# A change to a kernel

A Trainium2 kernel in Tile. Each change is traced through the code before it is run; then its result is given, and at the end why.

## The inputs

From the reference program:

~~~python
kernel_name = 'mk_adj_resnorm_d1_adj_256_054488'
def setup_inputs(seed: int = 0):
    np.random.seed(seed)
    _w = jnp.asarray
    def _rec_inputs():
        import jax
        import jax.numpy as jnp
        _gk = jax.random.key(seed)
        x = -7.109e-05 + 0.9999 * jax.random.normal(jax.random.fold_in(_gk, 1), (8, 2048, 256), jnp.float32)
        _a = jax.random.bernoulli(jax.random.fold_in(_gk, 2), 0.00390625, (2048, 2048))
        _a = jnp.logical_or(_a, jnp.swapaxes(_a, -1, -2))
        _a = jnp.logical_or(_a, jnp.eye(2048, dtype=bool))
        adj = _a.astype(jnp.int32)
        return x, adj
    x, adj = _rec_inputs()
    def _L0_gnn_setup():
        import jax, jax.numpy as jnp
        import numpy as np
        EPS = 1e-05
        def _layernorm(x, g, b):
            mu = jnp.mean(x, axis=-1, keepdims=True)
            var = jnp.mean(jnp.square(x - mu), axis=-1, keepdims=True)
            return (x - mu) * jax.lax.rsqrt(var + EPS) * g + b
        key = jax.random.key(seed)
        ks = jax.random.split(key, 8)
        F, N, C, H = (4096, 64, 256, 8)
        x = jax.random.normal(ks[0], (F, N, C), dtype=jnp.float32)
        adj = jax.random.randint(ks[1], (N, N), 0, 2, dtype=jnp.int32)
        adj = jnp.maximum(adj, jnp.eye(N, dtype=jnp.int32))
        s = 1.0 / np.sqrt(C)
        w_qkv = jax.random.normal(ks[2], (C, 3 * C), dtype=jnp.float32) * s
        w1 = jax.random.normal(ks[3], (C, C), dtype=jnp.float32) * s
        b1 = jnp.zeros((C,), dtype=jnp.float32)
        w2 = jax.random.normal(ks[4], (C, C), dtype=jnp.float32) * s
        b2 = jnp.zeros((C,), dtype=jnp.float32)
        ln1_g = jnp.ones((C,), jnp.float32)
        ln1_b = jnp.zeros((C,), jnp.float32)
        ln2_g = jnp.ones((C,), jnp.float32)
        ln2_b = jnp.zeros((C,), jnp.float32)
        return {'x': x, 'adj': adj, 'w_qkv': w_qkv, 'ln1_g': ln1_g, 'ln1_b': ln1_b, 'ln2_g': ln2_g, 'ln2_b': ln2_b, 'w1': w1, 'b1': b1, 'w2': w2, 'b2': b2}
    _L0_gnn_all = _L0_gnn_setup()
    _L0_gnn_in = {k: v for k, v in _L0_gnn_all.items() if k in ('w_qkv', 'ln1_g', 'ln1_b', 'ln2_g', 'ln2_b', 'w1', 'b1', 'w2', 'b2', )}
    del _L0_gnn_all
    return {
        "x": x,
        "adj": adj,
        "L0_gnn_w_qkv": _L0_gnn_in["w_qkv"],
        "L0_gnn_ln1_g": _L0_gnn_in["ln1_g"],
        "L0_gnn_ln1_b": _L0_gnn_in["ln1_b"],
        "L0_gnn_ln2_g": _L0_gnn_in["ln2_g"],
        "L0_gnn_ln2_b": _L0_gnn_in["ln2_b"],
        "L0_gnn_w1": _L0_gnn_in["w1"],
        "L0_gnn_b1": _L0_gnn_in["b1"],
        "L0_gnn_w2": _L0_gnn_in["w2"],
        "L0_gnn_b2": _L0_gnn_in["b2"],
    }
~~~

## The kernel

This version passes the check below.

~~~python
import math
from collections import deque
from contextlib import ExitStack
import concourse.bass as bass
import concourse.tile as tile
from concourse import mybir
from concourse._compat import with_exitstack
from concourse.masks import make_identity
F32 = mybir.dt.float32
BF16 = mybir.dt.bfloat16
I32 = mybir.dt.int32
I8 = mybir.dt.int8
F8 = mybir.dt.float8e5
AF = mybir.ActivationFunctionType
ALU = mybir.AluOpType
AX = mybir.AxisListType
P = 128
H = 8
D = 32
CH = 512
EPS = 1e-5
SUM_MIN = 1e-25
SUM_MAX = 1e19
BANK, MORE, WAIT, TURNED, ROOM, INPUTS = -1, -2, -3, -4, -5, -10
STEP, UNIT, TURN, KEPT = 2200, 1024, 1400, 2200
MASKED = -57344.0
CODE = -5.0
BIG = 2.0 ** 64
LOWEST = -3.0e38
def stats(nc, small, t, mhalf):
    st = small.tile([P, nc.vector.BN_STATS_DIM], F32, name="st")
    nc.vector.bn_stats(st, t)
    mv = small.tile([P, nc.vector.BN_AGGR_DIM], F32, name="mv")
    nc.vector.bn_aggr(mv, st)
    rs = small.tile([P, 1], F32, name="rs")
    nc.gpsimd.tensor_scalar(rs, mv[:, 1:2], EPS, 1.0, op0=ALU.add, op1=ALU.mult)
    nc.gpsimd.tensor_tensor(rs, rs, mhalf, ALU.pow)
    return mv, rs
def in_columns(nc, out, lhsT, rhs, start, stop):
    for r in range(0, P, D):
        nc.tensor.matmul(out[r:r + D], lhsT[:, r:r + D], rhs, start=start, stop=stop)
def normalize(nc, dst, t, mv, rs):
    nc.vector.tensor_scalar(dst, t, mv[:, 0:1], rs, op0=ALU.subtract, op1=ALU.mult)
@with_exitstack
def fast_path(ctx, tc, cst, x, adj, out, RS):
    nc = tc.nc
    F, N, C = x.shape
    NCK, TPC, MB = N // CH, CH // P, N // P
    LD = 3
    dp = ctx.enter_context(tc.tile_pool(name="dp", bufs=1, space=bass.MemoryType.DRAM))
    mkp = ctx.enter_context(tc.tile_pool(name="mkp", bufs=MB // 2 + 1))
    ld = ctx.enter_context(tc.tile_pool(name="ld", bufs=LD))
    kp = ctx.enter_context(tc.tile_pool(name="kp", bufs=3 * NCK))
    qp = ctx.enter_context(tc.tile_pool(name="qp", bufs=6))
    vp = ctx.enter_context(tc.tile_pool(name="vp", bufs=3 * NCK))
    pp = ctx.enter_context(tc.tile_pool(name="pp", bufs=11))
    work = ctx.enter_context(tc.tile_pool(name="work", bufs=1))
    yp = ctx.enter_context(tc.tile_pool(name="yp", bufs=2))
    op = ctx.enter_context(tc.tile_pool(name="op", bufs=1))
    small = ctx.enter_context(tc.tile_pool(name="small", bufs=4))
    ps_s = [ctx.enter_context(tc.tile_pool(name=f"ps_s{i}", bufs=1, space=bass.MemoryType.PSUM)) for i in range(3)]
    ps_x = [ctx.enter_context(tc.tile_pool(name=f"ps_x{i}", bufs=1, space=bass.MemoryType.PSUM)) for i in range(2)]
    ctx.enter_context(tc.manual_schedule())
    ident, identb, wqkv, w1s, w2s = cst["ident"], cst["identb"], cst["wqkv"], cst["w1s"], cst["w2s"]
    state = {"pair": 0, "side": None, "turn": 0, "turned": False, "holder": None, "tails": 0, "credit": 0}
    def columns(out, lhsT, rhs, start, stop):
        state["credit"] -= 4 * out.shape[-1]
        in_columns(nc, out, lhsT, rhs, start, stop)
    def transposes(ps, src, ident=ident):
        state["credit"] -= TURN
        for j, s in enumerate(src):
            nc.tensor.transpose(ps[:, j * P:(j + 1) * P], s, ident)
    def score_pair():
        i = state["pair"]
        state["pair"] = (i + 1) % 3
        return ps_s[i].tile([P, 2, CH], F32, name=f"s{i}")
    def bank(dt=F32):
        shape = [P, CH] if dt == F32 else [P, 2, CH]
        if state["side"] is not None:
            i = 1 - state["side"]
            return ps_x[i].tile(shape, dt, name=f"x{i}")
        i = state["turn"]
        state["turn"] = (i + 1) % 5
        pool = ps_s[i] if i < 3 else ps_x[i - 3]
        return pool.tile(shape, dt, name=f"s{i}" if i < 3 else f"x{i - 3}")
    live = [None] * LD
    def take(shape, dt):
        live.pop(0)
        live.append(ld.tile(shape, dt, name="in"))
        return live[-1]
    def give(t):
        live[:] = [None if u is t else u for u in live]
    MD = dp.tile([NCK, MB // 2, P, 2 * CH // 4], I32, name="md")
    MK = {}
    def words(mask):
        return mask.rearrange("p b q -> p (b q)").bitcast(I32)
    def mask_piece(t, qc, k):
        MK[t, qc, k] = mkp.tile([P, 2, CH], F8, name="mask")
        return MK[t, qc, k]
    def mask_blocks(qc, mc, cv, to=None):
        for half in range(2):
            yield BANK
            ps = bank(BF16)
            for r in range(2):
                for j in range(TPC):
                    rr = 2 * half + r
                    nc.tensor.transpose(ps[:, r, j * P:(j + 1) * P], cv[:, j, rr * P:(rr + 1) * P], identb)
            k = 2 * mc + half
            m = to[half] if to else mask_piece(0, qc, k)
            if half:
                nc.vector.tensor_tensor(m, ps, cst["ones"][:, 0:1, None].to_broadcast([P, 2, CH]), ALU.min, saturate=False)
            else:
                nc.scalar.copy(m.bitcast(I8), ps)
            nc.sync.dma_start(MD[qc, k], words(m))
    def load_mask(f, qc, k):
        nc.sync.dma_start(words(mask_piece(f, qc, k)), MD[qc, k])
    QT, KT, V, XT = {}, {}, {}, {}
    XD = [dp.tile([NCK, P, 2, CH], F32, name=f"xd{f}") for f in range(F)]
    def queries(f, c, xT):
        for g in range(2):
            yield from channels(QT, qp, "qT", (f, c, g), xT, g * P)
    def turn_rows(xc, xT):
        for a in range(2):
            yield BANK
            ps = bank()
            transposes(ps, [xc[:, j, a * P:(a + 1) * P] for j in range(TPC)])
            nc.scalar.copy(xT[:, a, :], ps)
    def turn(f, c):
        yield INPUTS - 2
        xc, xT = take([P, TPC, C], F32), take([P, 2, CH], F32)
        nc.sync.dma_start(xc, x[f, c * CH:(c + 1) * CH, :].rearrange("(j p) c -> p j c", p=P))
        yield 5
        yield from turn_rows(xc, xT)
        give(xc)
        yield 1
        nc.sync.dma_start(XD[f][c], xT)
        XT[f, c] = xT
        give(xT)
    def channels(store, pool, name, key, xT, k0):
        yield BANK
        ps = bank()
        for a in range(2):
            if a:
                yield MORE
            columns(ps, wqkv[:, a, k0:k0 + P], xT[:, a, :], start=(a == 0), stop=(a == 1))
        store[key] = pool.tile([P, CH], F32, name=name)
        nc.scalar.copy(store[key], ps)
    def reload(f, c):
        while (f, c) not in XT:
            yield 1
        yield INPUTS - 1
        xT = take([P, 2, CH], F32)
        nc.sync.dma_start(xT, XD[f][c])
        yield 5
        return xT
    def project(f, c, g, xT=None):
        if xT is None:
            xT = yield from reload(f, c)
            while len(KT) < (2 * f + g) * NCK + c:
                yield 1
        yield from channels(KT, kp, "kT", (f, c, g), xT, C + g * P)
        yield BANK
        ps = bank()
        for j in range(TPC):
            if j:
                yield MORE
            for a in range(2):
                columns(ps[:, j * P:(j + 1) * P], xT[:, a, j * P:(j + 1) * P],
                        wqkv[:, a, 2 * C + g * P:2 * C + (g + 1) * P], start=(a == 0), stop=(a == 1))
        v = vp.tile([P, TPC, P], F32, name="v")
        nc.scalar.copy(v, ps.rearrange("p (j c) -> p j c", c=P))
        V[f, c, g] = v
        give(xT)
    PT, O, OT, RC = {}, {}, {}, {}
    def scores(item):
        f, qc, g, mb = item
        pt = PT[item] = pp.tile([P, 4, CH], F32, name="p")
        ps2 = [score_pair() for _ in range(2)]
        for half in (1, 0):
            for j in range(2):
                r = D * (2 * half + j)
                nc.tensor.matmul(ps2[half][:, j, :], KT[f, mb // TPC, g][r:r + D, (mb % TPC) * P:(mb % TPC + 1) * P],
                                 QT[f, qc, g][r:r + D, :], start=True, stop=True)
        for half, ps in enumerate(ps2):
            nc.vector.tensor_tensor(pt[:, 2 * half:2 * half + 2, :], ps,
                                    MK[f, qc, mb // 2][:, mb % 2, None, :].to_broadcast([P, 2, CH]), ALU.add)
    def exponentials(item):
        nc.scalar.activation(PT[item], PT[item], AF.Exp, scale=1.0 / math.sqrt(D))
    LAST = MB - 1
    def values(item):
        f, qc, g, mb = item
        grp = (f, qc, g)
        if mb == 0:
            i = state["side"]
            O[grp] = ps_x[i].tile([P, CH], F32, name=f"x{i}")
        for h in range(4):
            r = D * h
            nc.tensor.matmul(O[grp][r:r + D, :], V[f, mb // TPC, g][:, mb % TPC, r:r + D], PT[item][:, h, :],
                             start=(mb == 0), stop=(mb == LAST))
        if mb == LAST:
            OT[grp] = op.tile([P, CH], F32, name=f"oT{g}")
            nc.scalar.copy(OT[grp], O.pop(grp))
    POOLED = (0, 3, 6, 8, 11, 13, 15)
    MOVED = ((2, 5, 9, 12), (1, 4, 7, 10, 14))
    ENDED = (13, 15)
    SUM = 4
    def add_up(item):
        f, qc, g, mb = item
        for chain in MOVED:
            if mb in chain[1:]:
                nc.gpsimd.dma_start(PT[f, qc, g, chain[0]], PT.pop(item), accum_op=ALU.add)
        if mb in POOLED[1:] and not ((f, qc, g) == items[-1][:3] and mb in ENDED):
            first = PT[f, qc, g, POOLED[0]]
            nc.gpsimd.tensor_tensor(first, first, PT.pop(item), ALU.add)
    def norm(t):
        mv = small.tile([P, TPC, nc.vector.BN_AGGR_DIM], F32, name="mv")
        for j in range(TPC):
            st = small.tile([P, nc.vector.BN_STATS_DIM], F32, name="st")
            nc.vector.bn_stats(st, t[:, j, :])
            nc.vector.bn_aggr(mv[:, j, :], st)
            yield 1
        rs = small.tile([P, TPC], F32, name="rs")
        nc.gpsimd.tensor_scalar(rs, mv[:, :, 1], EPS, 1.0, op0=ALU.add, op1=ALU.mult)
        nc.gpsimd.tensor_tensor(rs, rs, cst["mhalf"], ALU.pow)
        nb = small.tile([P, TPC], F32, name="nb")
        nc.gpsimd.tensor_tensor(nb, mv[:, :, 0], rs, ALU.mult)
        nc.gpsimd.tensor_scalar(nb, nb, -1.0, 1.0, op0=ALU.mult, op1=ALU.mult)
        yield 2
        for j in range(TPC):
            nc.scalar.activation(t[:, j, :], t[:, j, :], AF.Identity, bias=nb[:, j:j + 1], scale=rs[:, j:j + 1])
            yield 1
    def rows(v):
        return v[:, None, :].to_broadcast([P, TPC, C])
    def denominator(f, qc, g, ready):
        grp = (f, qc, g)
        terms = [PT.pop((f, qc, g, chain[0])) for chain in MOVED + (POOLED,)]
        if (f, qc, g) == items[-1][:3]:
            terms[2:2] = [PT.pop((f, qc, g, b)) for b in ENDED]
        yield BANK
        ps = bank()
        for n, term in enumerate(terms):
            if n:
                yield MORE
            while n == len(terms) - 1 and state["now"] < ready:
                yield WAIT
            state["credit"] -= 4 * CH
            for h in range(4):
                r = D * h
                nc.tensor.matmul(ps[r:r + D, :], cst["ones"], term[:, h, :], start=(n == 0), stop=(n == len(terms) - 1))
        dT = op.tile([P, CH], F32, name="dT")
        nc.scalar.copy(dT, ps)
        yield 1
        yield BANK
        ps = bank()
        transposes(ps, [dT[:, j::TPC] for j in range(TPC)])
        if g == 0:
            RC[f, qc] = op.tile([P, TPC, H], F32, name="rc")
        rc = RC[f, qc]
        den = ps.rearrange("p (j c) -> p j c", c=P)[:, :, ::D]
        nc.vector.reciprocal(rc[:, :, 4 * g:4 * g + 4], den)
        nc.vector.tensor_tensor(RS[:, 0], RS[:, 0], den, ALU.add)
        nc.vector.tensor_tensor(RS[:, 1], RS[:, 1], den, ALU.min)
        if g == 1:
            begin = items.index((f, qc, g, LAST)) + SUM + 2
            start(begin, outcome(f, qc) if (f, qc) != (F - 1, NCK - 1) else finish(f, qc), begin)
    def outcome(f, qc):
        yield ROOM
        state["tails"] += 1
        xin = x[f, qc * CH:(qc + 1) * CH, :].rearrange("(p j) c -> p j c", p=P)
        y = yp.tile([P, TPC, C], F32, name="y")
        yield from divide(f, qc, y)
        nc.gpsimd.dma_start(y, xin, accum_op=ALU.add)
        begin = items.index((f, qc, 1, LAST)) + SUM + 2
        start(begin + 10, tail(f, qc, y, xin), begin + 26)
    def divide(f, qc, y):
        rc = RC.pop((f, qc))
        for gg in range(2):
            oT = OT.pop((f, qc, gg))
            yield BANK
            ps = bank()
            transposes(ps, [oT[:, j::TPC] for j in range(TPC)])
            nc.vector.tensor_tensor(y[:, :, gg * P:(gg + 1) * P].rearrange("p j (h d) -> p j h d", d=D),
                                    ps.rearrange("p (j h d) -> p j h d", h=4, d=D),
                                    rc[:, :, 4 * gg:4 * gg + 4, None].to_broadcast([P, TPC, 4, D]), ALU.mult)
    def tail(f, qc, y, xin):
        yield from norm(y)
        yield from feed_forward(y)
        yield 1
        z = y
        yield from norm(z)
        nc.gpsimd.tensor_tensor(z, z, rows(cst["g2r"]), ALU.mult)
        yield 1
        nc.gpsimd.tensor_tensor(z, z, rows(cst["be2r"]), ALU.add)
        yield 1
        nc.gpsimd.dma_start(z, xin, accum_op=ALU.add)
        yield 7
        yield from norm(z)
        nc.sync.dma_start(out[f, qc * CH:(qc + 1) * CH, :].rearrange("(p j) c -> p j c", p=P), z)
        state["tails"] -= 1
    def norm_halves(t):
        both = []
        for h in range(0, TPC, 2):
            mv = small.tile([P, 2, nc.vector.BN_AGGR_DIM], F32, name="mv")
            for j in range(2):
                st = small.tile([P, nc.vector.BN_STATS_DIM], F32, name="st")
                nc.vector.bn_stats(st, t[:, h + j, :])
                nc.vector.bn_aggr(mv[:, j, :], st)
            rs = small.tile([P, 2], F32, name="rs")
            nc.gpsimd.tensor_scalar(rs, mv[:, :, 1], EPS, 1.0, op0=ALU.add, op1=ALU.mult)
            nc.gpsimd.tensor_tensor(rs, rs, cst["mhalf"][:, 0:2], ALU.pow)
            nb = small.tile([P, 2], F32, name="nb")
            nc.vector.scalar_tensor_tensor(nb, mv[:, :, 0], -1.0, rs, op0=ALU.mult, op1=ALU.mult)
            both.append((h, rs, nb))
        for h, rs, nb in both:
            for j in range(2):
                nc.scalar.activation(t[:, h + j, :], t[:, h + j, :], AF.Identity, bias=nb[:, j:j + 1], scale=rs[:, j:j + 1])
    def finish(f, qc):
        y = yp.tile([P, TPC, C], F32, name="y")
        xr, xb = state["rows"], take([P, TPC, C], F32)
        yield from divide(f, qc, y)
        nc.vector.tensor_tensor(y, y, xr, ALU.add)
        norm_halves(y)
        nc.vector.tensor_tensor(xb, xr, rows(cst["be2r"]), ALU.add)
        yield from feed_forward(y)
        z = y
        norm_halves(z)
        for h in range(0, TPC, 2):
            nc.vector.tensor_tensor(z[:, h:h + 2], z[:, h:h + 2], rows(cst["g2r"])[:, h:h + 2], ALU.mult)
            nc.vector.tensor_tensor(z[:, h:h + 2], z[:, h:h + 2], xb[:, h:h + 2], ALU.add)
        norm_halves(z)
        dst = out[f, qc * CH:(qc + 1) * CH, :].rearrange("(p j) c -> p j c", p=P)
        for h in range(0, TPC, 2):
            nc.sync.dma_start(dst[:, h:h + 2], z[:, h:h + 2])
    def feed_forward(y):
        yield TURNED
        state["turned"] = True
        yT = work.tile([P, 2, CH], F32, name="turned")
        for a in range(2):
            yield BANK
            ps = bank()
            transposes(ps, [y[:, j, a * P:(a + 1) * P] for j in range(TPC)])
            nc.scalar.activation(yT[:, a, :], ps, AF.Identity, bias=cst["be1c"][:, a:a + 1], scale=cst["g1c"][:, a:a + 1])
        yield 1
        nc.gpsimd.tensor_tensor(y, y, rows(cst["g1r"]), ALU.mult)
        yield 1
        nc.gpsimd.tensor_tensor(y, y, rows(cst["be1b2r"]), ALU.add)
        hT = work.tile([P, 2, CH], F32, name="hT")
        for d in range(2):
            yield BANK
            ps = bank()
            for a in range(2):
                if a:
                    yield MORE
                columns(ps, w1s[:, a, d * P:(d + 1) * P], yT[:, a, :], start=(a == 0), stop=(a == 1))
            nc.scalar.activation(hT[:, d, :], ps, AF.Relu, bias=cst["b1s"][:, d:d + 1], scale=1.0)
        state["turned"] = False
        yield 1
        z = y
        for jj in range(0, TPC, 2):
            yield BANK
            ps = bank()
            for j in range(jj, jj + 2):
                if j > jj:
                    yield MORE
                for d in range(2):
                    columns(ps[:, (j - jj) * C:(j - jj + 1) * C], hT[:, d, j * P:(j + 1) * P], w2s[:, d, :],
                            start=(d == 0), stop=(d == 1))
            nc.vector.tensor_tensor(z[:, jj:jj + 2, :], ps.rearrange("p (b c) -> p b c", c=C), z[:, jj:jj + 2, :], ALU.add)
    fill = []
    def start(t, gen, due):
        fill.append([t, gen, 1, due])
        fill.sort(key=lambda e: e[3])
    def resume(e, t):
        e[2] = next(e[1], None)
        state["holder"] = e if e[2] in (MORE, WAIT) else None if state["holder"] is e else state["holder"]
        if e[2] is None:
            fill.remove(e)
        elif e[2] > 0:
            e[0] = t + e[2]
    def advance(t, finish=False):
        state["credit"] = min(max(state["credit"], 0) + STEP, KEPT)
        state["now"] = t
        free = not state["holder"]
        def more():
            if state["holder"] and state["holder"][2] == WAIT:
                return False
            due = [e[3] for e in fill if e[2] == BANK and e[0] <= t or e is state["holder"]]
            return finish or state["credit"] >= UNIT or min(due) <= t
        if state["holder"]:
            resume(state["holder"], t)
            while state["holder"] and more():
                resume(state["holder"], t)
        inputs = True
        for e in list(fill):
            while e[2] is not None and e[0] <= t and e is not state["holder"]:
                if e[2] == BANK:
                    if not free or not more():
                        break
                    free = False
                elif e[2] < INPUTS:
                    inputs = inputs and not any(u is not None for u in live[:INPUTS - e[2]])
                    if not inputs:
                        break
                elif e[2] == TURNED and state["turned"] or e[2] == ROOM and state["tails"] == 2:
                    break
                resume(e, t)
            while e is state["holder"] and more():
                resume(e, t)
    items = [(f, qc, g, mb) for f in range(F) for qc in range(NCK) for g in range(2) for mb in range(MB)]
    LEAD = 2
    FRAME = 2 * NCK * MB
    def ask(f, c):
        xT = yield from reload(f, c)
        yield from queries(f, c, xT)
        give(xT)
    NEXT = {1: [(turn, 0)], 2: [(ask, 1)], 20: [(turn, 1)], 34: [(ask, 2)], 40: [(project, 0, 0)], 50: [(turn, 2)],
            60: [(project, 1, 0)], 66: [(ask, 0), (ask, 3)], 72: [(turn, 3)], 80: [(project, 2, 0)], 92: [(project, 3, 0)],
            100: [(project, 0, 1)], 104: [(project, 1, 1)], 108: [(project, 2, 1)], 112: [(project, 3, 1)]}
    def begin():
        todo = deque((qc, c) for qc in range(NCK) for c in range(NCK))
        rows, cols = [], deque()
        def fetch():
            if todo:
                qc, c = todo.popleft()
                t = pp.tile([P, 4, CH], F32, name="p").bitcast(I32)
                nc.sync.dma_start(t, adj[qc * CH:(qc + 1) * CH, c * CH:(c + 1) * CH].rearrange("(j p) m -> p j m", p=P))
                cols.append((qc, c, t))
        for c in range(NCK):
            rows.append(pp.tile([P, 4, CH], F32, name="p"))
            xc = rows[c][:, 0:2, :].rearrange("p a (b c) -> p (a b) c", c=C)
            nc.sync.dma_start(xc, x[0, c * CH:(c + 1) * CH, :].rearrange("(j p) c -> p j c", p=P))
            fetch()
        fetch()
        while cols:
            qc, c, col = cols.popleft()
            if c % 2 == 0:
                two = pp.tile([P, 4, CH], F32, name="p").rearrange("p a q -> p (a q)").bitcast(BF16)
            cv = two[:, c % 2 * TPC * CH:(c % 2 + 1) * TPC * CH].rearrange("p (j m) -> p j m", m=CH)
            for half, what in enumerate((CODE, MASKED)):
                part = slice(half * 2 * P, (half + 1) * 2 * P)
                nc.vector.tensor_scalar(cv[:, :, part], col[:, :, part], 0.0, what, op0=ALU.is_le, op1=ALU.mult)
            fetch()
            xT = rows[c][:, 2:4, :]
            if qc == 0:
                yield from turn_rows(rows[c][:, 0:2, :].rearrange("p a (b c) -> p (a b) c", c=C), xT)
                nc.sync.dma_start(XD[0][c], xT)
                XT[0, c] = xT
                if c == 0:
                    yield from queries(0, 0, xT)
                yield from project(0, c, 0, xT)
            elif qc == 1:
                yield from project(0, c, 1, xT)
            if qc and c % 2 == 0:
                out4 = take([P, 4, 2, CH], F8)
                give(out4)
            yield from mask_blocks(qc, c, cv, [out4[:, c % 2 * 2 + i] for i in range(2)] if qc else None)
            if (qc, c) == (1, NCK - 1):
                for k in range(LEAD):
                    scores(items[k])
                exponentials(items[0])
    for _ in begin():
        pass
    state["side"] = 0
    for t, (f, qc, g, mb) in enumerate(items):
        if g == 1 and mb % 2 and (f + 1 < F or qc + 1 < NCK):
            load_mask(f + (qc + 1) // NCK, (qc + 1) % NCK, mb // 2)
        for what, *which in NEXT.get(t % FRAME, []):
            to = f if what is ask and which[0] else f + 1
            if to < F:
                at = (0, 0, 0) if what is turn else (which[0], 0, 0) if what is ask else (0, which[1], which[0] * TPC)
                start(t, what(to, *which), t + 3 * MB if what is turn else items.index((to, *at)) - LEAD - 1)
        if t == len(items) - MB // 2:
            state["rows"] = take([P, TPC, C], F32)
            nc.sync.dma_start(state["rows"], x[f, qc * CH:(qc + 1) * CH, :].rearrange("(p j) c -> p j c", p=P))
        if t:
            advance(t)
        if t + 1 < len(items):
            exponentials(items[t + 1])
        if t + LEAD < len(items):
            nf, _, ng, nmb = items[t + LEAD]
            t0 = t
            while (nf, nmb // TPC, ng) not in V:
                advance(t0, finish=True)
                t0 += 1
            scores(items[t + LEAD])
        values(items[t])
        add_up(items[t])
        if mb == LAST:
            start(t + 3, denominator(f, qc, g, t + SUM), t + SUM + 4)
    t = len(items)
    state["side"] = None
    while fill:
        t += 1
        advance(t, finish=True)
@with_exitstack
def general_path(ctx, tc, cst, x, adj, out):
    nc = tc.nc
    F, N, C = x.shape
    NT, NCK, TPC = N // P, N // CH, CH // P
    keep = ctx.enter_context(tc.tile_pool(name="gkeep", bufs=1))
    wk = ctx.enter_context(tc.tile_pool(name="gwork", bufs=1))
    small = ctx.enter_context(tc.tile_pool(name="gsmall", bufs=2))
    psp = ctx.enter_context(tc.tile_pool(name="gps", bufs=2, space=bass.MemoryType.PSUM))
    ident = cst["ident"]
    wqkv, w1s, w2s = cst["wqkv"], cst["w1s"], cst["w2s"]
    qsel = keep.tile([P, 2], F32, name="qsel")
    for i in range(4):
        for par in range(2):
            nc.gpsimd.memset(qsel[i * D:(i + 1) * D, par:par + 1], 1.0 / math.sqrt(D) / BIG if i % 2 == par else 0.0)
    KT = keep.tile([P, 2, N], F32, name="gk")
    QT = keep.tile([P, 2, N], F32, name="gq")
    V = keep.tile([P, NT, C], F32, name="gv")
    with tc.For_i(0, F, 1) as f:
        for c in range(NCK):
            xc = wk.tile([P, TPC, C], F32, name="gx")
            nc.sync.dma_start(xc, x[bass.ds(f, 1), c * CH:(c + 1) * CH, :].rearrange("o (j p) c -> p (o j) c", p=P))
            xT = wk.tile([P, 2, CH], F32, name="gxT")
            ps = psp.tile([P, 2, CH], F32, name="g")
            for a in range(2):
                for j in range(TPC):
                    nc.tensor.transpose(ps[:, a, j * P:(j + 1) * P], xc[:, j, a * P:(a + 1) * P], ident)
            nc.scalar.copy(xT, ps)
            for dst, k0 in ((KT, C), (QT, 0)):
                ps = psp.tile([P, 2, CH], F32, name="g")
                for g in range(2):
                    for a in range(2):
                        nc.tensor.matmul(ps[:, g, :], wqkv[:, a, k0 + g * P:k0 + (g + 1) * P], xT[:, a, :],
                                         start=(a == 0), stop=(a == 1))
                nc.scalar.copy(dst[:, :, c * CH:(c + 1) * CH], ps)
            ps = psp.tile([P, 2, CH], F32, name="g")
            psv = ps.rearrange("p a (b c) -> p (a b) c", c=C)
            for j in range(TPC):
                for a in range(2):
                    nc.tensor.matmul(psv[:, j, :], xT[:, a, j * P:(j + 1) * P], wqkv[:, a, 2 * C:],
                                     start=(a == 0), stop=(a == 1))
            nc.scalar.copy(V[:, c * TPC:(c + 1) * TPC, :], psv)
        with tc.For_i(0, N, P) as n0:
            xs = wk.tile([P, C], F32, name="gxs")
            nc.sync.dma_start(xs, x[bass.ds(f, 1), bass.ds(n0, P), :].rearrange("o p c -> p (o c)"))
            ai = wk.tile([P, N], I32, name="gai")
            nc.sync.dma_start(ai, adj[bass.ds(n0, P), :])
            adjs = wk.tile([P, N], F32, name="gadj")
            nc.vector.tensor_scalar(adjs, ai, 0.0, -1.0, op0=ALU.is_le, op1=ALU.mult)
            q = wk.tile([P, 2, P], F32, name="gqn")
            nc.vector.tensor_copy(q, QT[:, :, bass.ds(n0, P)])
            qz = wk.tile([P, 2, 2, P], F32, name="gqz")
            for par in range(2):
                nc.vector.tensor_scalar(qz[:, :, par, :], q, qsel[:, par:par + 1], None, op0=ALU.mult)
            y = wk.tile([P, C], F32, name="gy")
            for h in range(H):
                g, i = divmod(h, 4)
                j, par = divmod(i, 2)
                sm = wk.tile([P, N], F32, name="gsm")
                mx = small.tile([P, NCK], F32, name="gmx")
                for mc in range(NCK):
                    ps = psp.tile([P, CH], F32, name="g")
                    nc.tensor.matmul(ps, qz[64 * j:64 * j + 64, g, par, :],
                                     KT[64 * j:64 * j + 64, g, mc * CH:(mc + 1) * CH], start=True, stop=True)
                    nc.vector.tensor_tensor_reduce(
                        out=sm[:, mc * CH:(mc + 1) * CH], in0=ps, in1=adjs[:, mc * CH:(mc + 1) * CH], scale=BIG,
                        scalar=LOWEST, op0=ALU.add, op1=ALU.max, accum_out=mx[:, mc:mc + 1])
                nb = small.tile([P, 1], F32, name="gnb")
                nc.vector.tensor_reduce(nb, mx, AX.X, ALU.max, negate=True)
                sums = small.tile([P, 1], F32, name="gsum")
                nc.scalar.activation(sm, sm, AF.Exp, bias=nb, scale=1.0, accum_out=sums)
                rsum = small.tile([P, 1], F32, name="grs")
                nc.vector.reciprocal(rsum, sums)
                o = psp.tile([P, D], F32, name="go")
                for mc in range(NCK):
                    pt = psp.tile([P, TPC, P], F32, name="g")
                    for r in range(TPC):
                        nc.tensor.transpose(pt[:, r, :], sm[:, mc * CH + r * P:mc * CH + (r + 1) * P], ident)
                    pts = wk.tile([P, TPC, P], F32, name="gpt")
                    nc.scalar.copy(pts, pt)
                    for r in range(TPC):
                        m = mc * TPC + r
                        nc.tensor.matmul(o, pts[:, r, :], V[:, m, h * D:(h + 1) * D], start=(m == 0), stop=(m == NT - 1))
                nc.vector.tensor_scalar(y[:, h * D:(h + 1) * D], o, rsum, None, op0=ALU.mult)
            nc.vector.tensor_tensor(y, y, xs, ALU.add)
            mv, rs = stats(nc, small, y, cst["mhalf"][:, 0:1])
            normalize(nc, y, y, mv, rs)
            nc.vector.tensor_tensor(y, y, cst["g1r"], ALU.mult)
            nc.vector.tensor_tensor(y, y, cst["be1r"], ALU.add)
            py = psp.tile([P, 2, P], F32, name="g")
            for a in range(2):
                nc.tensor.transpose(py[:, a, :], y[:, a * P:(a + 1) * P], ident)
            yT = wk.tile([P, 2, P], F32, name="gyT")
            nc.scalar.copy(yT, py)
            ph = psp.tile([P, 2, P], F32, name="g")
            for d in range(2):
                for a in range(2):
                    nc.tensor.matmul(ph[:, d, :], w1s[:, a, d * P:(d + 1) * P], yT[:, a, :], start=(a == 0), stop=(a == 1))
            hT = wk.tile([P, 2, P], F32, name="ghT")
            for d in range(2):
                nc.scalar.activation(hT[:, d, :], ph[:, d, :], AF.Relu, bias=cst["b1s"][:, d:d + 1], scale=1.0)
            pf = psp.tile([P, C], F32, name="g")
            for d in range(2):
                nc.tensor.matmul(pf, hT[:, d, :], w2s[:, d, :], start=(d == 0), stop=(d == 1))
            z = wk.tile([P, C], F32, name="gz")
            nc.vector.tensor_tensor(z, pf, y, ALU.add)
            nc.vector.tensor_tensor(z, z, cst["b2r"], ALU.add)
            mv, rs = stats(nc, small, z, cst["mhalf"][:, 0:1])
            normalize(nc, z, z, mv, rs)
            nc.vector.tensor_tensor(z, z, cst["g2r"], ALU.mult)
            nc.vector.tensor_tensor(z, z, cst["be2r"], ALU.add)
            nc.vector.tensor_tensor(z, z, xs, ALU.add)
            mv, rs = stats(nc, small, z, cst["mhalf"][:, 0:1])
            normalize(nc, z, z, mv, rs)
            nc.sync.dma_start(out[bass.ds(f, 1), bass.ds(n0, P), :].rearrange("o p c -> p (o c)"), z)
@with_exitstack
def kernel_body(
    ctx: ExitStack,
    tc: tile.TileContext,
    x: bass.AP,
    adj: bass.AP,
    w_qkv: bass.AP,
    ln1_g: bass.AP,
    ln1_b: bass.AP,
    ln2_g: bass.AP,
    ln2_b: bass.AP,
    w1: bass.AP,
    b1: bass.AP,
    w2: bass.AP,
    b2: bass.AP,
    out: bass.AP,
):
    nc = tc.nc
    F, N, C = x.shape
    assert C == H * D == 2 * P and N % CH == 0
    NCK, TPC = N // CH, CH // P
    const = ctx.enter_context(tc.tile_pool(name="const", bufs=1))
    cst = {}
    def weight(name, src):
        t = cst[name] = const.tile([P, 2, src.shape[1]], F32, name=name)
        nc.scalar.dma_start(t, src.rearrange("(a p) k -> p a k", p=P))
    def row_of(pool, name, v):
        t = cst[name] = pool.tile([P, C], F32, name=name)
        nc.gpsimd.dma_start(t, bass.AP(tensor=v.tensor, offset=v.offset, ap=[[0, P], [1, C]]))
    def cols_of(name, v):
        t = cst[name] = const.tile([P, 2], F32, name=name)
        nc.gpsimd.dma_start(t, v.rearrange("(a p) -> p a", p=P))
    weight("wqkv", w_qkv)
    weight("w1s", w1)
    weight("w2s", w2)
    cols_of("b1s", b1)
    cols_of("g1c", ln1_g)
    cols_of("be1c", ln1_b)
    for name, v in (("g1r", ln1_g), ("g2r", ln2_g), ("be2r", ln2_b), ("be1b2r", ln1_b)):
        row_of(const, name, v)
    with tc.tile_pool(name="tmp", bufs=1) as tmp:
        row_of(tmp, "b2r", b2)
        nc.gpsimd.tensor_tensor(cst["be1b2r"], cst["be1b2r"], cst.pop("b2r"), ALU.add)
    cst["ident"] = const.tile([P, P], F32, name="ident")
    make_identity(nc, cst["ident"])
    cst["identb"] = const.tile([P, P], BF16, name="identb")
    nc.vector.tensor_copy(cst["identb"], cst["ident"])
    cst["ones"] = const.tile([P, D], F32, name="ones")
    nc.gpsimd.memset(cst["ones"], 1.0)
    cst["mhalf"] = const.tile([P, TPC], F32, name="mhalf")
    nc.gpsimd.memset(cst["mhalf"], -0.5)
    RS = const.tile([P, 2, TPC, H // 2], F32, name="RS")
    nc.gpsimd.memset(RS[:, 0], 0.0)
    nc.gpsimd.memset(RS[:, 1], 1.0)
    fast_path(tc, cst, x, adj, out, RS)
    with tc.tile_pool(name="gd", bufs=1) as gd, \
            tc.tile_pool(name="gdp", bufs=1, space=bass.MemoryType.PSUM) as gdp:
        ok = gd.tile([P, 2], F32, name="ok")
        nc.vector.tensor_reduce(ok[:, 0:1], RS[:, 0].rearrange("p a b -> p (a b)"), AX.X, ALU.add)
        nc.vector.tensor_reduce(ok[:, 1:2], RS[:, 1].rearrange("p a b -> p (a b)"), AX.X, ALU.min)
        nc.vector.tensor_scalar(ok[:, 0:1], ok[:, 0:1], SUM_MAX, None, op0=ALU.is_le)
        nc.vector.tensor_scalar(ok[:, 1:2], ok[:, 1:2], SUM_MIN, None, op0=ALU.is_ge)
        ps = gdp.tile([2, 1], F32, name="okp")
        nc.tensor.matmul(ps, ok, cst["ones"][:, 0:1], start=True, stop=True)
        n_ok = gd.tile([2, 1], F32, name="nok")
        nc.vector.tensor_copy(n_ok, ps)
        ps1 = gdp.tile([1, 1], F32, name="okq")
        nc.tensor.matmul(ps1, n_ok, cst["ones"][0:2, 0:1], start=True, stop=True)
        bad = gd.tile([1, 1], I32, name="bad")
        nc.vector.tensor_scalar(bad, ps1, 2.0 * P, None, op0=ALU.is_lt)
        flag = nc.values_load(bad[0:1, 0:1], min_val=0, max_val=1)
    with tc.If(flag > 0):
        with tc.tile_pool(name="grow", bufs=1) as grow:
            row_of(grow, "be1r", ln1_b)
            row_of(grow, "b2r", b2)
            general_path(tc, cst, x, adj, out)
_PRE = "L0_gnn_"
_INS = ["x", "adj"] + [_PRE + n for n in ("w_qkv", "ln1_g", "ln1_b", "ln2_g", "ln2_b", "w1", "b1", "w2", "b2")]
_OUTS = [((8, 2048, 256), "float32")]
def kernel(**inputs):
    import numpy as _np
    import concourse.bacc as _bacc
    import concourse.tile as _tile
    from concourse import mybir as _mybir
    from concourse.bass_utils import run_bass_kernel_spmd as _run
    nc = _bacc.Bacc("TRN2", target_bir_lowering=False, num_devices=1)
    arrays, args = {}, []
    for name in _INS:
        a = _np.ascontiguousarray(inputs[name])
        arrays[f"in_{name}_dram"] = a
        args.append(nc.dram_tensor(f"in_{name}_dram", a.shape, _mybir.dt.from_np(a.dtype), kind="ExternalInput").ap())
    for i, (shape, dtype) in enumerate(_OUTS):
        dt = _mybir.dt.from_np(_np.dtype(dtype))
        args.append(nc.dram_tensor(f"out_{i}_dram", shape, dt, kind="ExternalOutput").ap())
    with _tile.TileContext(nc) as tc:
        kernel_body(tc, *args)
    r = _run(nc, [arrays], core_ids=[0])
    return r.results[0]["out_0_dram"]
~~~

## The check

Each version is built for the chip and then run in the instruction-level simulator with its race detector on. The run must end, and the outputs must be finite and agree with the reference within bounds. A version can fail by a data race, a semaphore race, a deadlock, NaN or inf, wrong values, a read of memory that it has not written, or a refusal by the build. The simulator fills memory that was never written with NaN and refuses most reads of bytes that still belong to an earlier tile. Tile gives a tile its slot at its first write; tiles of one tag take their slots in the order in which the code first writes them, while other ready work may be reordered; a deadlock over slots is found when the kernel is built. The race detector takes semaphore waits and drains, with what follows from them, as order. Queue order serves between TensorE's matmuls and transposes, except in the row-tile case below; on another engine it does not order a compute instruction's write after an earlier compute instruction's read, whatever the distance. It also counts as data races, when nothing orders them, two engines on one PSUM bank and 32-partition quadrant, reads included; two matmuls from different row tiles of one tiling mode into one bank and quadrant; and two Pool instructions in which different Q7 cores both read or both write the same 16 partitions, the cores being counted from each operand's start partition. A wait on an engine's compute instruction covers its earlier compute instructions. Most reads of SBUF or PSUM bytes last written under another tensor's name are refused, padding included.

## Change 1, to the kernel above

~~~diff
--- before.py
+++ after.py
@@ -50,10 +50,10 @@
     dp = ctx.enter_context(tc.tile_pool(name="dp", bufs=1, space=bass.MemoryType.DRAM))
     mkp = ctx.enter_context(tc.tile_pool(name="mkp", bufs=MB // 2 + 1))
     ld = ctx.enter_context(tc.tile_pool(name="ld", bufs=LD))
-    kp = ctx.enter_context(tc.tile_pool(name="kp", bufs=3 * NCK))
-    qp = ctx.enter_context(tc.tile_pool(name="qp", bufs=6))
-    vp = ctx.enter_context(tc.tile_pool(name="vp", bufs=3 * NCK))
-    pp = ctx.enter_context(tc.tile_pool(name="pp", bufs=11))
+    kp = ctx.enter_context(tc.tile_pool(name="kp", bufs=3 * NCK - 1))
+    qp = ctx.enter_context(tc.tile_pool(name="qp", bufs=4))
+    vp = ctx.enter_context(tc.tile_pool(name="vp", bufs=3 * NCK - 1))
+    pp = ctx.enter_context(tc.tile_pool(name="pp", bufs=12))
     work = ctx.enter_context(tc.tile_pool(name="work", bufs=1))
     yp = ctx.enter_context(tc.tile_pool(name="yp", bufs=2))
     op = ctx.enter_context(tc.tile_pool(name="op", bufs=1))
@@ -414,8 +414,8 @@
         yield from queries(f, c, xT)
         give(xT)
     NEXT = {1: [(turn, 0)], 2: [(ask, 1)], 20: [(turn, 1)], 34: [(ask, 2)], 40: [(project, 0, 0)], 50: [(turn, 2)],
-            60: [(project, 1, 0)], 66: [(ask, 0), (ask, 3)], 72: [(turn, 3)], 80: [(project, 2, 0)], 92: [(project, 3, 0)],
-            100: [(project, 0, 1)], 104: [(project, 1, 1)], 108: [(project, 2, 1)], 112: [(project, 3, 1)]}
+            60: [(project, 1, 0)], 66: [(ask, 0), (ask, 3)], 72: [(turn, 3)], 80: [(project, 2, 0)], 100: [(project, 3, 0)],
+            104: [(project, 0, 1)], 108: [(project, 1, 1)], 112: [(project, 2, 1)], 116: [(project, 3, 1)]}
     def begin():
         todo = deque((qc, c) for qc in range(NCK) for c in range(NCK))
         rows, cols = [], deque()
~~~

### Trace

1. The diff, hunk by hunk.
- `kp` tag "kT" goes from 12 slots to 11, each [P,512] F32, 2 KiB per partition.
- `qp` tag "qT" goes from 6 slots to 4, 2 KiB each.
- `vp` tag "v" goes from 12 slots to 11, 2 KiB each.
- `pp` tag "p" goes from 11 slots to 12, each [P,4,512] F32, 8 KiB.
- `NEXT`: project (3,0) moves from 92 to 100, and the four g=1 projects move to 104, 108, 112, 116. The entry `66: [(ask, 0), (ask, 3)]` is unchanged.

2. Space: kp −2, qp −4, vp −2, pp +8 KiB. The sum is 0, so the SBUF total does not grow. No operand, shape or PSUM bank changes.

3. K and V. A frame is 128 items. K and V tiles have index 8f+4g+c. With 11 slots, 8 are held by frame f, and (f+1, 0..2, 0) take the three spares. Project (3,0) needs the slot of (f,0,0), last read by `values` at item 96+3=99. It starts at t=100, after `values(items[99])` was written. Project (0,1) at 104 needs (f,1,0), last at 103; (1,1) at 108 needs 107; (2,1) at 112 needs 111; (3,1) at 116 needs (f,0,1), last at 112+3=115. All close by one step, and `reload` adds `yield 5`.

4. Are late K and V ready for their scores? `while (nf, nmb // TPC, ng) not in V` finishes the fill before `scores`, and KT is stored before V in `project`. The first (f+1,·,1) score is issued at 142 of the frame count, well after 116. Closed.

5. pp with 12 slots: one more slot loosens its waits only. `begin` takes tiles in the same order. Closed.

6. Q with 4 slots: who holds them in frame 0? `queries(0,0)` writes tiles 0,1; ask 1 writes 2,3; ask 2 at 34 writes 4,5 over 0,1. Scores for item 31 were issued at t=29, so that is safe. At 66, `fill.sort(key=lambda e: e[3])` puts ask 3 (due 96−3=93) before ask 0 of f=1 (due 128−3=125). Ask 3 writes 6,7 over 2,3; QT(0,1,1) was last read by scores of item 63 at t=61. Safe.

7. Ask 0 of f=1 then writes tiles 8,9, which need the slots of QT(0,2,0) and QT(0,2,1). The last reads are scores of item 79 (written at t=77) and of item 95 (written at t=93). When is `nc.scalar.copy(store[key], ps)` for tile 9 written? Nothing in `ask` looks at QT.

8. Timing by hand. At 66 the inputs in `live` should allow ask 3 and ask 0 to take theirs beside project (1,0); after `yield 5` both wait for a bank at 71. Ahead of them are the end of the first tail, the denominator started at 66, and the `outcome` of qc=1 from 69 with two transposes. That reaches about 73. A `channels` bank costs 2×2048 against a credit of 2200 per step, hence two steps: ask 3 takes about 74 to 77, ask 0 about 78 to 81. `turn` 3 at 72 needs two free inputs and cannot go ahead while those are held. The second tail starts at 79 and spends about ten steps in `norm`; the next denominator starts at 82. Tile 8 falls near 79, after 77. Tile 9 falls near 81, some twelve steps before the scores at 93.

9. Can ScalarE wait there until item 95 is scored? `manual_schedule` is taken to keep the written order, and the Trainium skill says ScalarE's queue is strict FIFO. The copy for tile 9 precedes `exponentials(items[82])` and later ones. `values(82)` on TensorE waits for that exponential, and stands before `scores(items[95])` on the same in-order matmul stream. So the copy waits for scores 95, these stand behind values 82, and values 82 waits for the exponential behind the copy. A cycle. The copy would need to slip to about t=92 to escape it: at 92, exp(92) is already written and scores 95 precede values 93.

10. Could the credit delay it that far? `max(state["credit"], 0) + STEP` forgets debt, so work goes on each step; the estimate has about ten steps of slack. Frames 1 to 6 repeat the pattern with the same request at 66. With the earlier six slots tiles 8,9 would reuse 2,3, free since t=61.

11. Weighing: K, V, pp and space close. The four Q slots do not fit ask 0 at 66, since qc=2 and qc=3 of frame f hold all four. The forecast is a slot deadlock, found when the kernel is built, with no earlier fault ahead of it.

Verdict before the run: it deadlocks (chance of passing: 5 in 100).

### Result

The version deadlocked.

~~~text
DeadlockException: Deadlock detected!
Tile qT_2714 (needed by I-2715, InstTensorCopy from kernel.py::147) is waiting for a slot of tag 'qT' (without tag= or offset=, a tile's tag is its name) of pool 'qp' (bufs=4); all of that tag's slots are held by qT_1864, qT_2585, qT_2628, qT_2671.
Tile x1_2740 (needed by I-2741, InstMatmult from kernel.py::41) is waiting for a slot of tag 'x1' (without tag= or offset=, a tile's tag is its name) of pool 'ps_x1' (bufs=1); all of that tag's slots are held by x1_2690.
Tile mask_2855 (needed by I-2856, InstDMACopy from kernel.py::116) is waiting for a slot of tag 'mask' (without tag= or offset=, a tile's tag is its name) of pool 'mkp' (bufs=9); all of that tag's slots are held by mask_2055, mask_2103, mask_2146, mask_2192, mask_2238, mask_2280, mask_2322, mask_2760, mask_2807.
If the tiles on a line above must be live at the same time, raise bufs= for their tag or give some of them another tag.
  line 704, in kernel: with _tile.TileContext(nc) as tc:
~~~

## Trying a fix

Steps 7 and 9 found this. qT_2714 is tile 9, waiting at `nc.scalar.copy(store[key], ps)`; by write order the holders qT_1864, qT_2585, qT_2628 and qT_2671 are tiles 5 to 8. A repair must start ask 0 late enough that its copies follow scores of item 95.

~~~diff
--- before.py
+++ after.py
@@ -415,5 +415,5 @@
         give(xT)
     NEXT = {1: [(turn, 0)], 2: [(ask, 1)], 20: [(turn, 1)], 34: [(ask, 2)], 40: [(project, 0, 0)], 50: [(turn, 2)],
-            60: [(project, 1, 0)], 66: [(ask, 0), (ask, 3)], 72: [(turn, 3)], 80: [(project, 2, 0)], 100: [(project, 3, 0)],
+            60: [(project, 1, 0)], 66: [(ask, 3)], 72: [(turn, 3)], 80: [(project, 2, 0)], 92: [(ask, 0)], 100: [(project, 3, 0)],
             104: [(project, 0, 1)], 108: [(project, 1, 1)], 112: [(project, 2, 1)], 116: [(project, 3, 1)]}
     def begin():
~~~

Started at 92, ask 0 reaches its first bank no earlier than 97 because of `yield 5`, while scores of item 95 are written at 93. The new risk is lateness: QT of the next frame is read at 126, and `scores` waits for V only. The second tail, a denominator and an outcome precede ask 0, which should end near 110. Its due of 125 ranks before every remaining project. All four slot counts and the space stay as changed. Chance of passing: 86 in 100.

The patched version passed the check.

The run confirms that starting ask 0 at 92 cures the deadlock for the check; the patched version was not run on a chip. Four `qT` slots stay, and only the early start of ask 0 is given up. The cause's "A repair must start ask 0 late enough" is too strong: returning `qp` to six slots also frees these tiles early, at 4 KiB more, untested for space.

## Why change 1 failed

A new tile needs a free slot of its tag, here one that the tile four earlier held. In the passing kernel `bufs=6` gave ask 0's two tiles the slots of qc=1, last read by scores written by t=61. With four slots they take those of qc=2, and the second copy waits for scores written at t=93. Written many steps before them, it holds up work in front of those scores, which closes the cycle. Starting at 92 and waiting through `yield 5` puts both copies after the scores.

On a chip. The build stops while the instructions are being ordered, so no program exists and nothing reaches a chip.

The trace in hindsight. The forecast of the trace was right, and steps 7 and 9 decide the case. Step 8's "Tile 9 falls near 81, some twelve steps before the scores at 93" is late: the bank `x1_2740` precedes `mask_2760`, read as the t=81 load, and a new bank opens only in a step after the copy's, so the copy is at t=79 or earlier, at least fourteen steps ahead. Its "Tile 8 falls near 79, after 77" is late too: at that step's own two steps for each bank, tile 8's copy is at t=77 or earlier, though the message shows that `qT_2671` got its slot all the same. Step 9's "exponentials(items[82])" shifts likewise to item 80 or earlier. Its chain through the exponentials holds, but the message shows a shorter one that the trace did not name: `I-2741`, a matmul written ahead of scores 95, waits for bank x1, which the stuck copy has yet to empty. The result settles the credit doubt of step 10. Steps 3 and 4 recount correctly, and the patched version keeps those slots and times.

To carry over. When a rotating pool is shrunk, recount for every early request which older tile's slot it takes and when that tile's last reader is written. A prefetch whose time was left unchanged may now be written ahead of that reader. It deadlocks if the reader in turn waits, directly or through a queue, for work held up by the prefetch.
